# A change to a kernel

A Trainium2 kernel in raw Bass. Each change is traced through the code before it is run; then its result is given, and at the end why.

## The inputs

The reference program's inputs, by name, type and shape:

~~~text
x: float32 [4096, 128]
adj: float32 [4096, 4096]
L0_gnn_W: float32 [128, 128]
L0_gnn_B: float32 [128]
L1_gnn_gat_W: float32 [3, 128, 128]
L1_gnn_gat_a: float32 [3, 256, 1]
L1_gnn_edge_Wih: float32 [384, 128]
L1_gnn_edge_Whh: float32 [384, 128]
L1_gnn_edge_bih: float32 [384]
L1_gnn_edge_bhh: float32 [384]
L1_gnn_node_Wih: float32 [384, 128]
L1_gnn_node_Whh: float32 [384, 128]
L1_gnn_node_bih: float32 [384]
L1_gnn_node_bhh: float32 [384]
~~~

## The kernel

This version passes the check below. Parts that the changes do not touch are left out, as marked.

~~~python
from contextlib import ExitStack
import concourse.bass as bass
from concourse import mybir
F32 = mybir.dt.float32
BF16 = mybir.dt.bfloat16
FP8 = mybir.dt.float8e4
U32 = mybir.dt.uint32
I32 = mybir.dt.int32
U8 = mybir.dt.uint8
ALU = mybir.AluOpType
ACT = mybir.ActivationFunctionType
AX = mybir.AxisListType.X
P = 128
# ... lines 14 to 19 left out
CHUNKS = 5
# ... lines 21 to 29 left out
REC = 4
RECS = REC * CHUNKS + 1
# ... lines 32 to 36 left out
WIDTH, GROUPS, WIDE = 512, 4, 32
# ... lines 38 to 77 left out
def build(nc, d, out):
# ... lines 79 to 84 left out
    with root:
# ... lines 86 to 94 left out
        m["ident"] = m["eye"][:, 0:P]
# ... lines 96 to 104 left out
        m["before"] = sb("before", [P, P], F32)
# ... lines 106 to 110 left out
        m["rec_all"] = sb("rec_all", [P, NT, RECS], F32)
        m["bm"] = sb("bm", [P, NT, 2], F32)
        m["last"] = sb("last", [P, NT, SEG], F32)
# ... lines 114 to 163 left out
def constants(nc, ctx, sb, sem, m, bufs, d):
# ... lines 165 to 184 left out
    def _(pool):
# ... lines 186 to 198 left out
        pool.memset(m["ident"][:, :], 0.0).then_inc(s_fill, 1)
        pool.wait_ge(s_fill, 1)
        for t, op, fill in (("ident", ALU.not_equal, 1.0), ("identb", ALU.not_equal, 1.0),
# ... lines 202 to 240 left out
def load_diagonal(sp, m, bufs, adj_d, t):
    diagonal = adj_d.rearrange("a b -> (a b)")[bass.ds(t * P * (N + 1), P, step=N + 1)]
    sp.dma_start(m["rec_all"][:, t, RECS - 1:RECS], diagonal.unsqueeze(1), allow_slow_non_contiguous=True)\
# ... lines 244 to 258 left out
def extract(nc, ctx, sb, ps, sem, m, bufs, d, table_d, padded_d, msg_d):
    FOUR = 4
# ... lines 261 to 311 left out
    names = ("s_off", "s_wt", "s_mid", "s_dist", "s_scan", "s_sign", "s_turn", "s_mask", "s_cnt", "s_base", "s_pay",
             "s_edge", "s_idx", "s_q", "s_sq", "s_exp", "s_prod", "s_sum", "s_dg", "s_kept", "s_neg", "s_var", "s_rs",
             "s_shift", "s_h", "s_ht", "s_htc", "s_v", "s_chain")
    (s_off, s_wt, s_mid, s_dist, s_scan, s_sign, s_turn, s_mask, s_cnt, s_base, s_pay,
     s_edge, s_idx, s_q, s_sq, s_exp, s_prod, s_sum, s_dg, s_kept, s_neg, s_var, s_rs,
# ... lines 317 to 375 left out
    def _(pool):
# ... lines 377 to 383 left out
            pool.tensor_copy(m["last"][:, bass.ds(t, 1), :], pay[:, b, VAL + 7:VAL + CAND:8].unsqueeze(1))\
                .then_inc(s_kept, 1)
        def windows(t, b):
# ... lines 387 to 389 left out
            for v in range(WINDOWS):
                side = v // (WINDOWS // 2)
                c = v - side
                last = pool.tensor_scalar(S[:, b, v, :], m["iota"][:, side * HALF:(side + 1) * HALF],
                                          m["rec_all"][:, t, RROW * CHUNKS + c:RROW * CHUNKS + c + 1],
                                          wt[:, b, c:c + 1], ALU.is_equal, ALU.mult)
            last.then_inc(s_prod, 1)
        def power(t, b):
            pool.wait_ge(s_var, t + 1)
# ... lines 399 to 438 left out
    def _(dve):
# ... lines 440 to 446 left out
        def windows(t, b):
            for v in range(WINDOWS):
                side = v // (WINDOWS // 2)
                c = v - side
                last = dve.tensor_scalar(S[:, b, v, :], m["iota"][:, side * HALF:(side + 1) * HALF],
                                         m["rec_all"][:, t, RROW * CHUNKS + c:RROW * CHUNKS + c + 1],
# ... lines 453 to 465 left out
        def step(t, b, h):
# ... lines 467 to 471 left out
            if packed:
                record = m["rec_all"][:, t - 1, :]
                groups = m["rec_all"][:, t - 1, 0:REC * CHUNKS].rearrange("p (g c) -> p g c", c=CHUNKS)
# ... lines 475 to 531 left out
            if packed:
# ... lines 533 to 537 left out
                ch.mark(dve.tensor_scalar(z[:, a, :], record[:, RVAL * CHUNKS:RECS], TINY, None, ALU.max))
# ... lines 539 to 593 left out
        ch.link(dve.tensor_reduce(bad[:, 3, :], m["last"][:, :, :], AX, ALU.max))
# ... lines 595 to 605 left out
    def _(act):
# ... lines 607 to 627 left out
        def diagonal(t, b):
# ... lines 629 to 632 left out
            act.activation(SD[:, b, :], m["ident"][:, :], ACT.Copy, scale=wt[:, b, CHUNKS:CHUNKS + 1])\
                .then_inc(s_dg, 1)
        def spread_of(t, b):
# ... lines 636 to 642 left out
            act.activation(junk[:, :], psY[:, b, 0:P], ACT.Square, bias=negm[:, b:b + 1], scale=1.0 / ROOT,
                           accum_out=rstd[:, b:b + 1]).then_inc(s_var, 1)
# ... lines 645 to 656 left out
        def step(t, b, h):
# ... lines 658 to 660 left out
            elif scanned:
                sign(t, b, 0)
                keep(t - 1, 3)
            elif not over(t, NT + 1):
# ... lines 665 to 700 left out
    def _(pe):
        pe.wait_ge(s_w0, 64)
        for k in range(HEADS):
            pe.transpose(psH[:, k * P:(k + 1) * P], gw[:, k, :], m["ident"][:, :])
        pe.transpose(pa, a6, m["ident"][0:2 * HEADS, 0:2 * HEADS]).then_inc(s_at, 1)
# ... lines 706 to 719 left out
        for g in range(NG):
# ... lines 721 to 724 left out
            for j in range(FOUR):
                last = pe.transpose(psE[:, g % 2, j * P:(j + 1) * P], x_group(m, g)[:, j, :], m["ident"][:, :])
# ... lines 727 to 770 left out
        def turn_h(t, b):
            pe.wait_ge(s_h, t + 1)
            pe.transpose(psH[:, 0:P], hrow[:, b, :], m["ident"][:, :]).then_inc(s_ht, 1)
# ... lines 774 to 817 left out
def first_norm_dense(nc, root, ctx, sb, ps, sem, m, d, table_d, padded_d):
    FOUR = 4
# ... lines 820 to 832 left out
    s_var, s_sd = sem("s_var_fd", ctx), sem("s_sd_fd", ctx)
# ... lines 834 to 850 left out
    psM = ps("psM_fd", [P, 2, FOUR, P], F32, ctx)
# ... lines 852 to 913 left out
    def _(pool):
# ... lines 915 to 919 left out
        def power(g, b, h):
            pool.wait_ge(s_var, g + 1)
# ... lines 922 to 931 left out
    def _(act):
# ... lines 933 to 938 left out
        def copy(g, b, h):
            act.wait_ge(s_ht, g + 1)
            act.sem_inc(s_ga, 1)
            act.activation(hT[:, bass.ds(g * FOUR, FOUR), :], psM[:, b, :, :], ACT.Copy).then_inc(s_htc, 1)
        all_groups(act, copy)
    @block.tensor
    def _(pe):
        pe.wait_ge(s_w0, 32)
        def product(g, b, h):
# ... lines 948 to 951 left out
            for j in range(FOUR):
                last = pe.matmul(psM[:, b, j, :], yb[:, b, j, :], w["W0"][:, :], start=True, stop=True)
# ... lines 954 to 956 left out
        for i in range(4):
            for g in range(3):
                pe.transpose(pw[:, i, g * P:(g + 1) * P], raw[:, i, g, :], m["ident"][:, :])
        for k in range(HEADS):
            pe.transpose(pg[:, k * P:(k + 1) * P], w["gatW"][:, k, :], m["ident"][:, :])
        pe.transpose(pa, a6[:, :], m["ident"][0:2 * HEADS, 0:2 * HEADS]).then_inc(s_t, 1)
# ... lines 963 to 969 left out
        def turn(g, b):
# ... lines 971 to 974 left out
            for j in range(FOUR):
                last = pe.transpose(psM[:, b, j, :], H[:, g * FOUR + j, :], m["ident"][:, :])
# ... lines 977 to 990 left out
        pe.transpose(pg[:, 3 * P:3 * P + 8], bsum[:, :], m["ident"][0:8, 0:8]).then_inc(s_b8, 1)
    @block.vector
    def _(dve):
# ... lines 994 to 1007 left out
        def rows(g, b, h, last_one=False):
# ... lines 1009 to 1013 left out
            ch.mark(dve.tensor_tensor(four, psM[:, b, :, :], four, ALU.add))
# ... lines 1015 to 1025 left out
            dve.tensor_scalar(w["rstd"][:, bass.ds(g * FOUR, FOUR)], mv[:, :, 1], EPS, None, ALU.add)\
                .then_inc(s_var, 1)
# ... lines 1028 to 1088 left out
class Gru:
    def __init__(self, tag, ctx, place, ps, sem, m, w, hb, supT, s_h, s_supc):
# ... lines 1091 to 1105 left out
        self.psH, self.psN = bank[:, 0, :], bank[:, 1, :]
# ... lines 1107 to 1110 left out
        self.s_nsc = sem("s_nsc" + tag, ctx)
# ... lines 1112 to 1116 left out
        self.s_var = sem("s_var3" + tag, ctx)
        self.s_root = sem("s_root" + tag, ctx)
        self.s_out = sem("s_rows" + tag, ctx)
    def turn_h(self, pe, t, b, landed):
        pe.wait_ge(self.s_h[b], landed)
        if not (isinstance(t, int) and t < 1):
            pe.wait_ge(self.s_nsc, t)
        pe.sem_inc(self.s_gt, 1)
        pe.transpose(self.psH, self.hb[:, b, :], self.m["ident"][:, :]).then_inc(self.s_ht, 1)
# ... lines 1126 to 1129 left out
    def support(self, pe, t, b):
# ... lines 1131 to 1133 left out
        for k in range(HEADS):
            last = pe.matmul(self.psN, self.w["gatW"][:, k, :], self.supT[:, b, k + 1, :],
                             start=(k == 0), stop=(k == HEADS - 1))
        last.then_inc(self.s_ns, 1)
    def copy_support(self, act, t, b):
        act.wait_ge(self.s_ns, t + 1)
        act.sem_inc(self.s_ga, 1)
        act.activation(self.nsT[:, b, :], self.psN, ACT.Copy, scale=1.0 / HEADS).then_inc(self.s_nsc, 1)
# ... lines 1142 to 1149 left out
            pe.matmul(psG[:, j, 0:2 * P], self.hT[:, b, :], w["hh"][:, j, 0:2 * P], start=False, stop=False)
            pe.matmul(psG[:, j, 3 * P:4 * P], self.hT[:, b, :], w["hh"][:, j, 2 * P:3 * P],
                      start=False, stop=False)
    def from_supports(self, pe, t, b):
        pe.wait_ge(self.s_nsc, t + 1)
        pe.sem_inc(self.s_gt, 1)
        for j in range(2):
            last = pe.matmul(self.psG[:, b, j, 0:3 * P], self.nsT[:, b, :] if j else self.supT[:, b, 0, :],
                             self.w["ih"][:, j, :], start=False, stop=True)
        last.then_inc(self.s_gru, 1)
    def tanh_rz(self, act, t, b):
        act.wait_ge(self.s_gru, t + 1)
        act.sem_inc(self.s_ga, 1)
        act.activation(self.g1[:, b, :, :], self.psG[:, b, :, 0:2 * P], ACT.Tanh, scale=0.5).then_inc(self.s_g1, 1)
    def tanh_n(self, act, t, b):
        act.wait_ge(self.s_nn, t + 1)
        act.sem_inc(self.s_ga, 1)
        act.activation(self.nt[:, b, :, :], self.nn[:, b, :, :], ACT.Tanh).then_inc(self.s_nt, 1)
    def n_input(self, dve, ch, t, b, part):
        nn, psG = self.nn[:, b], self.psG[:, b]
        if part == 0:
            dve.wait_ge(self.s_g1, t + 1)
            dve.sem_inc(self.s_gv, 1)
            ch.mark(dve.scalar_tensor_tensor(nn[:, :, :], self.g1[:, b, :, 0:P], 1.0, psG[:, :, 3 * P:4 * P],
                                             ALU.add, ALU.mult))
        elif part == 1:
            ch.wait()
            dve.scalar_tensor_tensor(nn[:, :, :], nn[:, :, :], 0.5, psG[:, :, 2 * P:3 * P],
                                     ALU.mult, ALU.add).then_inc(self.s_nn, 1)
    def blend(self, dve, ch, t, b, landed, part):
        m, w, hb = self.m, self.w, self.hb
        g1, nt, df, oo, st, mv = self.g1[:, b], self.nt[:, b], self.df, self.oo, self.st, self.mv[:, b, :]
        if part == 0:
            dve.wait_ge(self.s_nt, t + 1)
            dve.wait_ge(self.s_h[b], landed)
            dve.sem_inc(self.s_gv, 1)
            ch.mark(dve.tensor_tensor(df[:, :, :], spread(hb[:, b, :], 1, [P, 2, P]), nt[:, :, :], ALU.subtract))
            return
        ch.wait()
        if part == 1:
            ch.mark(dve.scalar_tensor_tensor(df[:, :, :], g1[:, :, P:2 * P], 1.0, df[:, :, :], ALU.add, ALU.mult))
        elif part == 2:
            ch.mark(dve.scalar_tensor_tensor(df[:, :, :], df[:, :, :], 0.5, nt[:, :, :], ALU.mult, ALU.add))
        elif part == 3:
            ch.mark(dve.tensor_tensor(oo[:, :], df[:, 0, :], df[:, 1, :], ALU.add))
        elif part == 4:
            ch.mark(dve.scalar_tensor_tensor(w["H"][:, t, :], oo[:, :], m["rec_all"][:, t, RECS - 1:RECS],
                                             hb[:, b, :], ALU.mult, ALU.add))
        elif part == 5:
            dve.sem_inc(self.s_res, 1)
            ch.mark(dve.bn_stats(st[:, :], w["H"][:, t, :]))
        elif part == 6:
            ch.mark(dve.bn_aggr(mv, st[:, :]))
        elif part == 7:
            dve.tensor_scalar(self.root[:, b, :], mv[:, 1:2], EPS, None, ALU.add).then_inc(self.s_var, 1)
    def power(self, pool, t, b):
        pool.wait_ge(self.s_var, t + 1)
        pool.sem_inc(self.s_gp, 1)
        pool.tensor_tensor(self.root[:, b, :], self.root[:, b, :], self.m["power"][:, 0:1], ALU.pow)\
            .then_inc(self.s_root, 1)
    def normalise(self, dve, t, b):
        dve.wait_ge(self.s_root, t + 1)
        dve.sem_inc(self.s_gv, 1)
        dve.tensor_scalar(self.w["H"][:, t, :], self.w["H"][:, t, :], self.mv[:, b, 0:1], self.root[:, b, :],
                          ALU.subtract, ALU.mult).then_inc(self.s_out, 1)
def second_layer(nc, ctx, sb, ps, sem, m, w, table_d, padded_d, out):
    e = edge_tables(sb, ctx)
    TPR = NT // ROUNDS
    SUB = WIDTH // P
    U, comb = m["U"], m["comb"]
    cnt = sb("cnt_all", [P, NT], F32, ctx)
    slots = sb("slots", [P, NT, CHUNKS], F32, ctx)
    lg = sb("lg", [P, ROUNDS, TPR, HEADS], F32, ctx)
    lk = sb("lk", [P, NT, HEADS], F32, ctx)
    none = sb("none_key", [P, NT, CHUNKS], F32, ctx)
    raw, bi, bh, bsum = w["raw"], w["bi"], w["bh"], w["bsum"]
    place = carve(m["maskT"][:, :, :].rearrange("p a b -> p (a b)"))
    K4 = HEADS + 1
    C = CHUNKS
    GB = 8
# ... lines 1230 to 1237 stand in the diff
        return [(k, o) for o in offsets for k in range(len(batches)) if begin[k] + o == t]
    G = place(GB, C, ROW)
    R = place(4, WINDOWS, HALF)
    S = place(3, WINDOWS, K4 * HALF)
    Q = [place(EDGES // 2).bitcast(BF16) for _ in range(3)]
    EO = place(2, C, HEADS * SLOTS)
    L = place(2, HEADS, SLOTS)
    E = place(2, HEADS, SLOTS)
    mrd = place(2, 2 * HEADS)
    rest = place(2, 2 * HEADS)
    parts = [place(3 * HEADS).bitcast(BF16).rearrange("p (j y) -> p j y", y=2 * HEADS) for _ in range(2)]
    den = place(2, HEADS)
    me = place(C, 2 * HEADS)
    le = place(2, C * HEADS)
    pe3 = place(2, C * HEADS)
    vr = place(2, C * HEADS)
    coef = place(2, C * HEADS)
    supT = place(3, K4, WIDE)
    nsT = place(WIDE)
    gr = place(2, WIDE)
    gz = place(2, WIDE)
    hn = place(2, WIDE)
    nn = place(2, WIDE)
    nt = place(2, WIDE)
    df = place(2, WIDE)
    both = place(WIDE)
    total = place(WIDE)
    oT = place(WIDE)
    st = place(BATCH, 6)
    mv = place(4, 2 * BATCH).rearrange("p b (t y) -> p b t y", y=2)
    rt = place(4, BATCH)
    shift = place(4, BATCH)
    H, hT = w["H"], m["yT"]
    psS = ps("psS", [P, 2 * K4 * HALF], F32, ctx)
    psL = ps("psL3", [P, 512], F32, ctx)
    psM = ps("psM3", [P, 512], F32, ctx)
    psN = ps("psN3", [P, WIDE], F32, ctx)
    psR = ps("psR3", [P, WIDE], F32, ctx)
    psZ = ps("psZ3", [P, WIDE], F32, ctx)
# ... lines 1277 to 1282 stand in the diff
        sem(n, ctx) for n in ("s_ch3", "s_l", "s_e", "s_logit", "s_raw1", "s_raw2", "s_wc", "s_bias", "s_bt", "s_bias8",
                              "s_idx_all", "s_mid_all"))
    s_back = [sem(f"s_back{i}", ctx) for i in range(2)]
    s_gath = [sem(f"s_gath3{q}", ctx) for q in range(GB)]
    names = ("s_hot", "s_eo", "s_l", "s_lgt", "s_p", "s_pn", "s_me", "s_mr", "s_le", "s_pe", "s_cf", "s_s0", "s_sup",
             "s_supc", "s_dist", "s_near", "s_stored", "s_ch4")
    (s_hot, s_eo, s_l, s_lgt, s_p, s_pn, s_me, s_mr, s_le, s_pe, s_cf, s_s0, s_sup,
     s_supc, s_dist, s_near, s_stored, s_ch) = (sem(n + "3", ctx) for n in names)
    names = ("s_ns", "s_nsc", "s_r", "s_z", "s_in", "s_hn", "s_gr", "s_gz", "s_hnb", "s_na", "s_nn", "s_nt", "s_ee",
             "s_o", "s_tr", "s_fin", "s_var", "s_root", "s_shift", "s_rows")
    (s_ns, s_nsc, s_r, s_z, s_in, s_hn, s_gr, s_gz, s_hnb, s_na, s_nn, s_nt, s_ee,
     s_o, s_tr, s_fin, s_var, s_root, s_shift, s_rows) = (sem(n + "4", ctx) for n in names)
    block = ctx.enter_context(nc.Block())
    def value(t, c):
        return m["rec_all"][:, t, RVAL * C + c:RVAL * C + c + 1]
    def chunk_of(v):
        return v if v < SIDE else v - 1
    def landed(t):
        return 16 * C * (t // GB + 1)
    def nth(k, j):
        return 2 * k + j + 1
    def h_of(k):
        a, n = batches[k]
        return hT[:, a:a + n, :].rearrange("p t i -> p (t i)")
    def width(k):
        return batches[k][1] * P
    @block.sync
    def _(sp):
        table = table_d.rearrange("(t p) c -> p t c", p=P)
        def load_h(k):
            a, n = batches[k]
            sp.wait_ge(s_hot, min(a + 3, NT))
            if k >= 2:
                sp.wait_ge(s_back[k % 2], 16 * (k // 2))
            sp.dma_start(H[:, a:a + n, :], table[:, a:a + n, 0:P]).then_inc(s_back[k % 2], 16)
        def store(k):
            a, n = batches[k]
            sp.wait_ge(s_rows, k + 1)
            sp.dma_start(out[a * P:(a + n) * P, :].rearrange("(t p) c -> p t c", p=P),
                         H[:, a:a + n, :]).then_inc(s_stored, 16)
        for r in range(ROUNDS):
            sp.wait_ge(s_e, r + 1)
            tiles = slice(r * TPR, (r + 1) * TPR)
            sp.dma_start(table[:, tiles, P:P + HEADS], lk[:, tiles, :],
                         allow_slow_non_contiguous=True).then_inc(s_out, 16)
        sp.wait_ge(s_l2, ROUNDS)
        for k in range(len(batches)):
            load_h(k)
            if k >= 4:
                store(k - 4)
        for k in range(len(batches) - 4, len(batches)):
            store(k)
        sp.wait_ge(s_stored, 16 * len(batches))
    @block.gpsimd
    def _(pool):
        AHEAD = 6
        def gather(t):
            if t >= GB:
                pool.wait_ge(s_sup, t - GB + 1)
                pool.wait_ge(s_le, t - GB + 1)
            for c in range(C):
                pool.indirect_dma_start(G[:, t % GB, c, :], None, padded_d[:, :],
                                        bass.IndirectOffsetOnAxis(ap=e["idx"][:, t, c:c + 1], axis=0))\
                    .then_inc(s_gath[t % GB], 16)
        def power(k):
            n = batches[k][1]
            pool.wait_ge(s_var, k + 1)
            pool.tensor_tensor(rt[:, k % 4, 0:n], rt[:, k % 4, 0:n], m["power"][:, 0:n], ALU.pow)\
                .then_inc(s_root, 1)
        pool.wait_ge(s_at, 1)
        pool.wait_ge(s_out, 16 * ROUNDS)
        for t in range(LAST + AHEAD):
            for k, _ in stages(t - AHEAD, 8):
                power(k)
            if t < NT:
                gather(t)
    @block.vector
    def _(dve):
        ch = Chain(dve, s_ch)
        by_head = [P, HEADS, SLOTS]
# ... lines 1363 to 1380 left out
        def softmax(t, part):
            b = t % 2
            if part == 0:
                dve.wait_ge(s_l, t + 1)
                ch.mark(dve.tensor_tensor(L[:, b, :, :],
                                          psL[:, 0:HEADS * SLOTS].rearrange("p (k s) -> p k s", s=SLOTS),
                                          spread(e["nb"][:, t, :], 1, by_head), ALU.add))
            elif part == 1:
                ch.wait()
                ch.mark(dve.tensor_reduce(mrd[:, b, 0:HEADS], L[:, b, :, :], AX, ALU.max))
            elif part == 2:
# ... lines 1392 to 1394 left out
            elif part == 3:
                dve.wait_ge(s_p, t + 1)
                ch.mark(dve.tensor_reduce(den[:, b, :], E[:, b, :, :], AX, ALU.add))
            elif part == 4:
                ch.wait()
                ch.mark(dve.reciprocal(mrd[:, b, HEADS:2 * HEADS], den[:, b, :]))
        def split(t, part):
# ... lines 1402 to 1406 left out
                ch.mark(dve.tensor_copy(parts[b][:, 0, :], mrd[:, b, :]))
            elif part == 1:
                ch.mark(dve.tensor_tensor(rest[:, b, :], mrd[:, b, :], parts[b][:, 0, :], ALU.subtract))
            elif part == 2:
                ch.mark(dve.tensor_copy(parts[b][:, 1, :], rest[:, b, :]))
            elif part == 3:
                dve.tensor_tensor(parts[b][:, 2, :], rest[:, b, :], parts[b][:, 1, :], ALU.subtract)\
                    .then_inc(s_pn, 1)
        def edges_of(x, b):
            return x[:, b, :].rearrange("p (c k) -> p c k", k=HEADS)
        def coefficients(t, part):
            b = t % 2
            if part == 0:
                dve.wait_ge(s_me, t + 1)
                dve.tensor_reduce(me[:, :, :], psM[:, 0:C * 6 * HEADS].rearrange("p (c j y) -> p c y j", j=3,
                                                                                 y=2 * HEADS), AX, ALU.add)\
                    .then_inc(s_mr, 1)
            elif part == 1:
                dve.wait_ge(s_mr, t + 1)
                dve.tensor_tensor(edges_of(le, b), G[:, t % GB, :, P:ROW], me[:, :, 0:HEADS], ALU.subtract)\
                    .then_inc(s_le, 1)
            elif part == 2:
                ch.mark(dve.tensor_tensor(edges_of(vr, b), me[:, :, HEADS:2 * HEADS],
                                          spread(m["rec_all"][:, t, RVAL * C:(RVAL + 1) * C], 2, [P, C, HEADS]),
                                          ALU.mult))
            elif part == 3:
                dve.wait_ge(s_pe, t + 1)
                ch.wait()
                ch.mark(dve.tensor_tensor(coef[:, b, :], pe3[:, b, :], vr[:, b, :], ALU.mult))
            elif part == 4:
                if t >= 3:
                    dve.wait_ge(s_sup, t - 2)
                ch.wait()
                shape = [P, SIDE, HEADS, HALF]
                for side in range(2):
                    first = side * SIDE
                    last = dve.tensor_tensor(
                        S[:, t % 3, first:first + SIDE, HALF:K4 * HALF].rearrange("p v (k i) -> p v k i", i=HALF),
                        spread(R[:, t % 4, first:first + SIDE, :], 2, shape),
                        spread(edges_of(coef, b)[:, chunk_of(first):chunk_of(first) + SIDE, :], 3, shape), ALU.mult)
                last.then_inc(s_cf, 1)
        def candidate(k, j, part):
            n = width(k)
            if part == 0:
                dve.wait_ge(s_gr, nth(k, j))
                dve.wait_ge(s_hnb, nth(k, j))
                if k:
                    dve.wait_ge(s_nt, nth(k - 1, j))
                dve.scalar_tensor_tensor(nn[:, j, 0:n], gr[:, j, 0:n], 1.0, hn[:, j, 0:n], ALU.add, ALU.mult)\
                    .then_inc(s_na, 1)
            else:
                dve.wait_ge(s_na, nth(k, j))
                dve.wait_ge(s_in, nth(k, j))
                dve.tensor_tensor(nn[:, j, 0:n], nn[:, j, 0:n], psI[:, 0:n], ALU.add).then_inc(s_nn, 1)
        def blend(k, j, part):
            n = width(k)
            if part == 0:
                dve.wait_ge(s_nt, nth(k, j))
                ch.mark(dve.tensor_tensor(df[:, j, 0:n], h_of(k), nt[:, j, 0:n], ALU.subtract))
            else:
                dve.wait_ge(s_gz, nth(k, j))
                ch.wait()
                dve.scalar_tensor_tensor(df[:, j, 0:n], gz[:, j, 0:n], 1.0, df[:, j, 0:n], ALU.add, ALU.mult)\
                    .then_inc(s_ee, 1)
        def collect(k, part):
            n = width(k)
            if part == 0:
                ch.mark(dve.tensor_tensor(total[:, 0:n], nt[:, 0, 0:n], nt[:, 1, 0:n], ALU.add))
            elif part == 1:
                dve.wait_ge(s_ee, nth(k, 1))
                ch.mark(dve.tensor_tensor(both[:, 0:n], df[:, 0, 0:n], df[:, 1, 0:n], ALU.add))
            else:
                if k:
                    dve.wait_ge(s_tr, k)
                ch.wait()
                dve.scalar_tensor_tensor(oT[:, 0:n], both[:, 0:n], 0.5, total[:, 0:n], ALU.mult, ALU.add)\
                    .then_inc(s_o, 1)
        def rows_of(k, i, part):
            a, n = batches[k]
            h = H[:, a + i, :]
# ... lines 1487 to 1493 stand in the diff
                ch.wait()
                ch.mark(dve.bn_stats(st[:, i, :], h))
            else:
                ch.wait()
                ch.mark(dve.bn_aggr(mv[:, k % 4, i, :], st[:, i, :]))
        def pair(k, first):
            a, n = batches[k]
            here = range(first, min(first + 2, n))
            for part in range(3):
                for i in here:
                    rows_of(k, i, part)
            if first + 2 >= n and here:
                ch.wait()
                dve.tensor_scalar(rt[:, k % 4, 0:n], mv[:, k % 4, 0:n, 1], EPS, None, ALU.add).then_inc(s_var, 1)
        def shifts(k):
            n = batches[k][1]
            dve.wait_ge(s_root, k + 1)
            if k >= 4:
                dve.wait_ge(s_rows, k - 3)
# ... lines 1513 to 1519 stand in the diff
                    candidate(k, 0, 0)
                    yield
                    candidate(k, 0, 1)
                    yield
                elif o == 3:
                    candidate(k, 1, 0)
                    yield
                elif o == 4:
                    candidate(k, 1, 1)
                    yield
                    blend(k, 0, 0)
                    yield
                    blend(k, 0, 1)
                    yield
                elif o == 5:
                    blend(k, 1, 0)
                    yield
                    blend(k, 1, 1)
                    yield
                    collect(k, 0)
                    yield
                    collect(k, 1)
                    yield
                    collect(k, 2)
                    yield
                elif o == 6:
                    pair(k, 0)
                    yield
                elif o == 7:
                    pair(k, 2)
                    yield
        def step(t):
            now, after, second = t < NT, t < NT - 1, 1 <= t <= NT
            work = gru(t)
            if now:
                softmax(t, 0)
            if after:
                one_hot(t + 1)
            if now:
                softmax(t, 1)
            if after:
                edge_logits(t + 1)
            if now:
                softmax(t, 2)
            next(work, None)
            next(work, None)
            if second:
                coefficients(t - 1, 0)
            if now:
                softmax(t, 3)
            next(work, None)
            if now:
                softmax(t, 4)
            if second:
                coefficients(t - 1, 1)
                coefficients(t - 1, 2)
            if now:
                split(t, 0)
            next(work, None)
            if now:
                split(t, 1)
            if second:
                coefficients(t - 1, 3)
            if now:
                split(t, 2)
                near_edges(t)
                split(t, 3)
            if second:
                coefficients(t - 1, 4)
            for _ in work:
                pass
        def record(at):
            return m["rec_all"][:, :, at * CHUNKS:(at + 1) * CHUNKS]
        def node_logits(r):
            dve.wait_ge(s_l2, r + 1)
            ch.link(dve.tensor_copy(lg[:, r, :, :].rearrange("p (q s) k -> p s q k", s=SUB), rows_l[r]))
            dve.scalar_tensor_tensor(lk[:, r * TPR:(r + 1) * TPR, :], lg[:, r, :, :], 0.2, lg[:, r, :, :],
                                     ALU.mult, ALU.max).then_inc(s_e, 1)
        def tables():
            bm = m["bm"]
# ... lines 1600 to 1631 left out
            node_logits(r)
        tables()
        one_hot(0)
        weights()
        edge_logits(0)
        for t in range(LAST + 1):
            step(t)
    @block.scalar
    def _(act):
        def distances(t):
            if t >= 3:
                act.wait_ge(s_me, t - 2)
            act.activation(Q[t % 3][:, :], m["iota"][:, :], ACT.Abs, bias=e["mid"][:, t:t + 1]).then_inc(s_dist, 1)
        def node_sum(t):
            act.wait_ge(s_hot, t + 1)
            if t >= 3:
                act.wait_ge(s_sup, t - 2)
            for v in range(WINDOWS):
                last = act.activation(S[:, t % 3, v, 0:HALF], R[:, t % 4, v, :], ACT.Copy,
                                      scale=value(t, chunk_of(v)))
            last.then_inc(s_s0, 1)
        def keep_sums(t):
            k = batch_of[t]
            at = (t - batches[k][0]) * P
            act.wait_ge(s_sup, t + 1)
            if k >= 3:
                act.wait_ge(s_z, nth(k - 3, 1))
            act.activation(supT[:, k % 3, :, at:at + P].rearrange("p k (s i) -> p s k i", i=HALF),
                           psS[:, :].rearrange("p (s k i) -> p s k i", k=K4, i=HALF), ACT.Copy).then_inc(s_supc, 1)
        def bias(j, g):
            return w["bias8"][:, j, g:g + 1]
        def keep_support(k):
            n = width(k)
            act.wait_ge(s_ns, k + 1)
            if k:
                act.wait_ge(s_z, nth(k - 1, 1))
            act.activation(nsT[:, 0:n], psN[:, 0:n], ACT.Copy, scale=1.0 / HEADS).then_inc(s_nsc, 1)
        def reset_gate(k, j):
            n = width(k)
            act.wait_ge(s_r, nth(k, j))
            if k == 0:
                act.wait_ge(s_b8, 1)
            if k:
                act.wait_ge(s_na, nth(k - 1, j))
            act.activation(gr[:, j, 0:n], psR[:, 0:n], ACT.Tanh, bias=bias(j, 0), scale=0.5).then_inc(s_gr, 1)
        def from_state(k, j):
            n = width(k)
            act.wait_ge(s_hn, nth(k, j))
            if k:
                act.wait_ge(s_na, nth(k - 1, j))
            act.activation(hn[:, j, 0:n], psH[:, 0:n], ACT.Identity, bias=bias(j, 3), scale=0.5).then_inc(s_hnb, 1)
        def update_gate(k, j):
            n = width(k)
            act.wait_ge(s_z, nth(k, j))
            if k:
                act.wait_ge(s_ee, nth(k - 1, j))
            act.activation(gz[:, j, 0:n], psZ[:, 0:n], ACT.Tanh, bias=bias(j, 1), scale=0.5).then_inc(s_gz, 1)
        def new_state(k, j):
            n = width(k)
            act.wait_ge(s_nn, nth(k, j))
            if k:
                act.wait_ge(s_o, k)
            act.activation(nt[:, j, 0:n], nn[:, j, 0:n], ACT.Tanh, bias=bias(j, 2)).then_inc(s_nt, 1)
        def normalise(k):
            a, n = batches[k]
            act.wait_ge(s_shift, k + 1)
            for i in range(n):
                last = act.activation(H[:, a + i, :], H[:, a + i, :], ACT.Identity, bias=shift[:, k % 4, i:i + 1],
                                      scale=rt[:, k % 4, i:i + 1])
            last.then_inc(s_rows, 1)
        def step(t):
            if t < NT:
                act.wait_ge(s_lgt, t + 1)
                act.activation(E[:, t % 2, :, :], L[:, t % 2, :, :], ACT.Exp).then_inc(s_p, 1)
            if 3 <= t < NT + 3:
                keep_sums(t - 3)
            if 1 <= t <= NT:
                b = (t - 1) % 2
                act.wait_ge(s_le, t)
                act.activation(pe3[:, b, :], le[:, b, :], ACT.Exp).then_inc(s_pe, 1)
# ... lines 1712 to 1718 stand in the diff
                    keep_support(k)
                    reset_gate(k, 0)
                elif o == 1:
                    from_state(k, 0)
                    update_gate(k, 0)
                elif o == 2:
                    reset_gate(k, 1)
                    from_state(k, 1)
                    new_state(k, 0)
                elif o == 3:
                    update_gate(k, 1)
                elif o == 4:
                    new_state(k, 1)
        act.wait_ge(s_of, 1)
        distances(0)
        for t in range(LAST + 2):
            step(t)
    @block.tensor
    def _(pe):
        def row_logits(t):
            pe.wait_ge(s_eo, t + 1)
            pe.wait_ge(s_hot, t + 1)
            if t >= 1:
                pe.wait_ge(s_lgt, t)
            for v in range(WINDOWS):
                side = v // SIDE
                last = pe.matmul(psL[side * HALF:(side + 1) * HALF, 0:HEADS * SLOTS], R[:, t % 4, v, :],
                                 EO[:, t % 2, chunk_of(v), :], start=(v % SIDE == 0), stop=(v % SIDE == SIDE - 1))
            last.then_inc(s_l, 1)
        def weighted_sums(t):
            pe.wait_ge(s_cf, t + 1)
            pe.wait_ge(s_s0, t + 1)
            if t >= 1:
                pe.wait_ge(s_supc, t)
            wide = K4 * HALF
            for v in range(WINDOWS):
                side = v // SIDE
                last = pe.matmul(psS[:, side * wide:(side + 1) * wide], G[:, t % GB, chunk_of(v), 0:P],
                                 S[:, t % 3, v, :], start=(v % SIDE == 0), stop=(v % SIDE == SIDE - 1))
            last.then_inc(s_sup, 1)
        def to_edges(t):
            pe.wait_ge(s_pn, t + 1)
            pe.wait_ge(s_near, t + 1)
            if t >= 1:
                pe.wait_ge(s_mr, t)
            y = 6 * HEADS
            for c in range(C):
                last = pe.matmul(psM[:, c * y:(c + 1) * y], Q[t % 3][:, c * P:(c + 1) * P],
                                 parts[t % 2][:, :, :].rearrange("p j y -> p (j y)"), start=True, stop=True)
            last.then_inc(s_me, 1)
        def gate(psum, k, j, g, of_h, of_x, done):
            n = width(k)
            x = nsT[:, 0:n] if j else supT[:, k % 3, 0, 0:n]
            if of_h:
                last = pe.matmul(psum[:, 0:n], w["hh"][:, j, g * P:(g + 1) * P], h_of(k), start=True, stop=not of_x)
            if of_x:
                last = pe.matmul(psum[:, 0:n], w["ih"][:, j, g * P:(g + 1) * P], x, start=not of_h, stop=True)
            last.then_inc(done, 1)
        def support(k):
            n = width(k)
# ... lines 1779 to 1785 stand in the diff
                                 start=(i == 0), stop=(i == HEADS - 1))
            last.then_inc(s_ns, 1)
        def reset_gate(k, j):
            if nth(k, j) > 1:
                pe.wait_ge(s_gr, nth(k, j) - 1)
            if j:
                pe.wait_ge(s_nsc, k + 1)
            gate(psR, k, j, 0, True, True, s_r)
        def update_gate(k, j):
            if nth(k, j) > 1:
                pe.wait_ge(s_gz, nth(k, j) - 1)
            gate(psZ, k, j, 1, True, True, s_z)
        def from_state(k, j):
            if nth(k, j) > 1:
                pe.wait_ge(s_hnb, nth(k, j) - 1)
            gate(psH, k, j, 2, True, False, s_hn)
        def from_input(k, j):
            if nth(k, j) > 1:
                pe.wait_ge(s_nn, nth(k, j) - 1)
# ... lines 1805 to 1816 stand in the diff
                row_logits(t)
            if 3 <= t < NT + 3:
# ... lines 1819 to 1825 stand in the diff
                    support(k)
                    reset_gate(k, 0)
                elif o == 1:
                    from_state(k, 0)
                    from_input(k, 0)
                    update_gate(k, 0)
                elif o == 2:
                    reset_gate(k, 1)
                    from_state(k, 1)
                else:
                    from_input(k, 1)
                    update_gate(k, 1)
        for r in range(ROUNDS):
            for s in range(SUB):
                last = pe.matmul(rows_l[r][:, s, :, :].rearrange("p q k -> p (q k)"), U[:, r, s * P:(s + 1) * P],
                                 comb[:, :, :].rearrange("p q k -> p (q k)"), start=True, stop=True)
            last.then_inc(s_l2, 1)
        for n, s in ((0, s_wt1), (2, s_wt2)):
            if n:
                pe.wait_ge(s_wc, 1)
            for i in range(2):
                for g in range(3):
                    last = pe.transpose(psW[:, i, g * P:(g + 1) * P], raw[:, n + i, g, :], m["ident"][:, :])
            last.then_inc(s, 1)
        pe.wait_ge(s_bias, 1)
        pe.transpose(pbias, bsum[0:8, :], m["ident"][0:8, 0:8]).then_inc(s_bt, 1)
        for t in range(LAST + 1):
            step(t)
def tile_by_tile(eng, step):
    step(0)
    with eng.Fori(1, NT) as t:
        step(t)
class DenseSum:
    def __init__(self, tag, ctx, place, ps, sem, m, s_ga, s_gt):
        self.m, self.s_ga, self.s_gt = m, s_ga, s_gt
        self.T = place(4, P)
        self.psT = ps("psT_" + tag, [P, 4, P], F32, ctx)
        self.s_turned = sem("s_turned_" + tag, ctx)
        self.s_copied = sem("s_copied_" + tag, ctx)
    def turn(self, pe, src, n, multiply):
        for c in range(NT // 4):
            for j in range(4):
                at = (4 * c + j) * P
                last = pe.transpose(self.psT[:, j, :], src[:, at:at + P], self.m["ident"][:, :])
            last.then_inc(self.s_turned, 1)
            pe.wait_ge(self.s_copied, n * (NT // 4) + c + 1)
            pe.sem_inc(self.s_gt, 1)
            for j in range(4):
                last = multiply(4 * c + j, self.T[:, j, :], c + j == 0, 4 * c + j == NT - 1)
        return last
    def copy(self, act, n):
        for c in range(NT // 4):
            act.wait_ge(self.s_turned, n * (NT // 4) + c + 1)
            act.sem_inc(self.s_ga, 1)
            act.activation(self.T[:, :, :], self.psT[:, :, :], ACT.Copy).then_inc(self.s_copied, 1)
def weights_dense(nc, ctx, sb, ps, sem, m, x_d, adj_d):
    place = carve(m["maskT"][:, :, :].rearrange("p a b -> p (a b)"))
    A, B, X = place(N), place(N), place(NT, P)
    s_x, s_a, s_q, s_e, s_wt, s_sum, s_y, s_ch = (
        sem(n + "_wd", ctx) for n in ("x", "a", "q", "e", "wt", "sum", "y", "ch"))
    s_gv, s_gp, s_ga, s_gt, s_gs = m["gates"]
    ds = DenseSum("wd", ctx, place, ps, sem, m, s_ga, s_gt)
    psY = ps("psY_d", [P, 512], F32, ctx)
    block = ctx.enter_context(nc.Block())
    @block.gpsimd
    def _(pool):
        pool.dma_start(X[:, :, :], x_d.rearrange("(t p) c -> p t c", p=P)).then_inc(s_x, 16)
    @block.sync
    def _(sp):
        def load(t):
            if not isinstance(t, int):
                sp.wait_ge(s_y, t)
                sp.sem_inc(s_gs, 1)
            sp.dma_start(A[:, :], adj_d[bass.ds(t * P, P), :]).then_inc(s_a, 16)
        tile_by_tile(sp, load)
    @block.vector
    def _(dve):
        ch = Chain(dve, s_ch)
        def weigh(t):
            ch.restart()
# ... lines 1906 to 1940 left out
def logits_dense(nc, ctx, sb, ps, sem, m, w, adj_d, logit_d):
# ... lines 1942 to 1992 left out
    def _(pe):
        def step(t):
# ... lines 1995 to 2004 left out
            pe.transpose(psR[0:K2, 0:P], l6[:, :], m["ident"][:, :]).then_inc(s_t, 1)
# ... lines 2006 to 2131 left out
~~~

## The check

Each version is built for the chip and then run in the instruction-level simulator with its race detector on. The run must end, and the outputs must be finite and agree with the reference within bounds. A version can fail by a data race, a semaphore race, a deadlock, NaN or inf, wrong values, a read of memory that it has not written, or a refusal by the build. The simulator fills memory that was never written with NaN and refuses most reads of bytes that still belong to an earlier tile.

## Change 1, to the kernel above

~~~diff
--- before.py
+++ after.py
@@ -1230,8 +1230,8 @@
     SIDE = WINDOWS // 2
     BATCH = 4
     WIDE = BATCH * P
-    batches = [(4 * k, 4) for k in range(7)] + [(28, 2), (30, 2)]
-    begin = [4 * k + 7 for k in range(9)]
+    batches = [(0, 2), (2, 3), (5, 3)] + [(4 * k, 4) for k in range(2, 7)] + [(28, 2), (30, 2)]
+    begin = [a + n + 3 for a, n in batches]
     LAST = begin[-1] + 12
     batch_of = {a + i: k for k, (a, n) in enumerate(batches) for i in range(n)}
     def stages(t, *offsets):
@@ -1277,6 +1277,8 @@
     psW = ps("psW", [P, 2, WIDE], F32, ctx)
     psI, psH = psW[:, 0, :], psW[:, 1, :]
     pbias = psN[:, 0:8]
+    LATE = len(batches) - 4
+    rows_at = [psN] * LATE + [psL, psM] * 2
     rows_l = [bank[:, 0:SUB * GROUPS * HEADS].rearrange("p (s q k) -> p s q k", q=GROUPS, k=HEADS)
               for bank in (psR, psZ)]
     s_c3, s_l2, s_e, s_out, s_wt1, s_wt2, s_wc, s_bias, s_bt, s_b8, s_at, s_of = (
@@ -1487,7 +1489,7 @@
             if part == 0:
                 dve.wait_ge(s_tr, k + 1)
                 dve.wait_ge(s_back[k % 2], 16 * (k // 2 + 1))
-                last = dve.scalar_tensor_tensor(h, psN[:, i * P:(i + 1) * P], m["rec_all"][:, a + i, RECS - 1:RECS], h,
+                last = dve.scalar_tensor_tensor(h, rows_at[k][:, i * P:(i + 1) * P], m["rec_all"][:, a + i, RECS - 1:RECS], h,
                                                 ALU.mult, ALU.add)
                 ch.mark(last)
             elif part == 1:
@@ -1513,7 +1515,7 @@
             dve.scalar_tensor_tensor(shift[:, k % 4, 0:n], mv[:, k % 4, 0:n, 0], -1.0, rt[:, k % 4, 0:n],
                                      ALU.mult, ALU.mult).then_inc(s_shift, 1)
         def gru(t):
-            for k, o in stages(t, 12, 2, 3, 4, 5, 6, 7):
+            for k, o in stages(t, 12, 7, 6, 5, 4, 3, 2):
                 if o == 12:
                     shifts(k)
                 elif o == 2:
@@ -1712,7 +1714,7 @@
                 node_sum(t - 1)
             if t < NT - 1:
                 distances(t + 1)
-            for k, o in stages(t, 13, 0, 1, 2, 3, 4):
+            for k, o in stages(t, 13, 4, 3, 2, 1, 0):
                 if o == 13:
                     normalise(k)
                 elif o == 0:
@@ -1779,7 +1781,9 @@
             pe.wait_ge(s_supc, batches[k][0] + batches[k][1])
             if k == 0:
                 pe.wait_ge(s_b8, 1)
-            if k >= 2:
+            if k:
+                pe.wait_ge(s_nsc, k)
+            if 2 <= k < LATE + 2:
                 pe.wait_ge(s_var, k - 1)
             for i in range(HEADS):
                 last = pe.matmul(psN[:, 0:n], w["gatW"][:, i, :], supT[:, k % 3, i + 1, 0:n],
@@ -1805,12 +1809,12 @@
             gate(psI, k, j, 2, False, True, s_in)
         def turn_rows(k):
             pe.wait_ge(s_o, k + 1)
-            if k + 1 < len(batches):
+            if k < LATE:
                 pe.wait_ge(s_nsc, k + 2)
-            else:
-                pe.wait_ge(s_var, k)
+            elif k >= LATE + 2:
+                pe.wait_ge(s_var, k - 1)
             for i in range(batches[k][1]):
-                last = pe.transpose(psN[:, i * P:(i + 1) * P], oT[:, i * P:(i + 1) * P], m["ident"][:, :])
+                last = pe.transpose(rows_at[k][:, i * P:(i + 1) * P], oT[:, i * P:(i + 1) * P], m["ident"][:, :])
             last.then_inc(s_tr, 1)
         def step(t):
             if t < NT:
@@ -1819,7 +1823,7 @@
                 weighted_sums(t - 3)
             if 1 <= t <= NT:
                 to_edges(t - 1)
-            for k, o in stages(t, 6, 0, 1, 2, 3):
+            for k, o in stages(t, 6, 3, 2, 1, 0):
                 if o == 6:
                     turn_rows(k)
                 elif o == 0:
~~~

### Trace

1. Hunks in diff order.
- Batches go from nine to ten, with `begin[k] = a+n+3`. This touches every `stages` call, `supT` (k%3), `mv`/`rt`/`shift` (k%4) and `s_back`.
- `LATE` and `rows_at` are new: bank psN, psL or psM for the turned rows.
- `rows_of` reads `rows_at[k]`.
- The DVE `gru` order of offsets becomes 12,7,6,5,4,3,2.
- The ACT order becomes 13,4,3,2,1,0.
- `support` adds a wait on `s_nsc` and bounds the `s_var` wait.
- `turn_rows` changes its waits and its target bank.
- The PE order becomes 6,3,2,1,0.

2. Numbers. The batches end at 32, so NT = 32. They are (0,2),(2,3),(5,3),(8,4),(12,4),(16,4),(20,4),(24,4),(28,2),(30,2). `begin` = 5,8,11,15,19,23,27,31,33,35 and LAST = 47. `LATE` = 6, so k=0..5 use psN, 6 and 8 use psL, 7 and 9 use psM. The spacings are 3,3,4,4,4,4,4,2,2. Two or three batches now share a step, which is new.

3. Are the inputs ready at offset 0? `keep_sums(t-3)` precedes the stages on ACT. Tile a+n-1 is kept at step a+n+2, before `begin`. `supT` slots: tile 30 (k=9, slot 0) is kept at ACT step 33 and waits `s_z >= nth(6,1)=14`, produced at PE step 27+3=30. Tile 8 (k=3) at step 11 needs batch 0's `s_z`, from PE step 8. Both are met.

4. psN reuse. `turn_rows(0)` at step 11 waits `s_nsc >= 2`, from `keep_support(1)` at step 8. `support(2)`, also at step 11 but after it in PE order, waits `s_var >= 1`. With n=2, `pair(0,0)` gives that at DVE step 11. The empty `pair(0,2)` is stopped by `and here`. `turn_rows(5)` is at 29, between `support(6)` at 27 and `support(7)` at 31, and the latter waits `s_var >= 6`. `support(8)` and `support(9)` need no `s_var`, because no later rows use psN; `pe.wait_ge(s_nsc, k)` orders them after `keep_support`.

5. psL and psM. Do rows overwrite live logits? `turn_rows(6)` at PE step 33 waits `s_o >= 7`, from `collect(6,2)` at DVE step 32. The last psL read, `softmax(31,0)`, is at DVE step 31, with chain waits between. psM is last read by `coefficients(31,0)` at step 32, while `turn_rows(7)` waits for `s_o >= 8` from step 36. k=8 waits `s_var >= 7` and k=9 waits `s_var >= 8`, the previous user of each bank. The width is at most 4*128 = 512 fp32, one 2 KiB bank, as the Trainium skill's "PSUM — Partial Sum Buffer" page sets. These accesses are legal and ordered.

6. Four-deep `rt`. k=9 writes slot 1 at DVE step 41. `normalise(5)` reads it at ACT step 36. The DVE has by then passed `s_nt` for `nth(9,1)`, issued at ACT step 39 behind it; the skill's tensor page calls ACT strict FIFO. k=8 writes slot 0 at 39 and `normalise(4)` is at 32. No fault found here.

7. Do counters keep their order when batches share a step? `s_r` is raised by (k,0) at offset 0 and (k,1) at offset 2. At spacing 2 both (k,1) and (k+1,0) fall in one step, and offset 2 runs first. `s_in`, `s_z`, `s_nn` and `s_nt` work out the same way. So the reversed order keeps `nth` truthful.

8. Early waits that reach into another engine's later step, spacing 3: `new_state(1,0)` at ACT step 10 waits `s_o >= 1`, from `collect(0,2)` at DVE step 10. ACT has already issued that step's `s_p` and `s_pe`, so the DVE gets there. At step 11, PE's `turn_rows(0)` precedes everything that `pair(0,0)` could hold up.

9. Spacing 2, batches 7 and 8. ACT step 33 `keep_support(8)` waits `s_z >= 16` from PE step 34. PE step 34 first runs `weighted_sums(31)`, needing `s_supc >= 31`, which ACT step 33's `keep_sums(30)` gave before its stages. Then `from_input(7,1)` needs `s_nn` 15, from DVE 33. It advances. PE step 34 `from_input(8,0)` waits `s_nn >= 16`, from `candidate(7,1,1)` at DVE step 35. In that step the DVE has only `shifts(5)` ahead, whose `s_root` and `s_rows >= 2` are reachable. It also advances. `new_state(8,0)` at ACT 35 waits `s_o >= 8`, from DVE 36, where offset 5 comes before offset 3; its inputs exist.

10. Batches 8 and 9, with batch 7 still behind. PE step 36 has offset 3 for k=8 (33+3), then offset 1 for k=9 (35+1): `from_state(9,0)`, then `from_input(9,0)`. That executes `pe.wait_ge(s_nn, nth(k, j) - 1)` with nth(9,0)=19, so `s_nn >= 18`. The 18th increment is `candidate(8,1,1)`, at offset 4: DVE step 33+4=37. Through DVE step 36 there are 16 increments from batches 0..7 and one from (8,0), so 17.

11. What does DVE step 37 run before it? The order is 12,7,6,5,4,3,2. Offsets 12 and 7 would need begins 25 and 30: none. Offset 6 needs begin 31: k=7. `pair(7,0)` calls `rows_of(7,0,0)`, whose first line is `dve.wait_ge(s_tr, k + 1)`, so `s_tr >= 8`. Only after it yields does offset 4 for k=8 come.

12. Who gives the eighth `s_tr`? Only `turn_rows(7)`, at offset 6: PE step 31+6=37. PE is in step 36, held at `from_input(9,0)`. `turn_rows(0..6)` have given 7. So PE waits for `s_nn` 18, DVE waits for `s_tr` 8, and each increment stands behind the other's wait on its own in-order stream. No other engine raises either semaphore.

13. Could this pattern occur earlier? It needs batch k+1 at offset 1 waiting on batch k's offset 4, with batch k-1 at offset 6 in that DVE step, which means spacings of 2 and 2. Only 31,33,35 has them. For `from_input(8,0)` the matching DVE step 35 has no begin of 29.

14. Weighing. The riskiest new PSUM accesses are closed by `s_o`, `s_var` and `s_nsc`, and the printed lines show no earlier race. The cycle in steps 10 to 12 depends on no timing and is met on every schedule. The forecast is that the run stops with PE at `from_input(9,0)` and DVE at `pair(7,0)`, a deadlock.

Verdict before the run: it deadlocks (chance of passing: 4 in 100).

### Result

The version deadlocked.

~~~text
DeadlockException: Deadlock detected!
simulate(): machine quiescent with 28 timeline(s) still parked — deadlock:
  Core 0: DVE waits for PE, PE waits for DVE.
  The program has branches, so an instruction said to be still to come may never run.
  Core 0: DVE is stuck at I-1
~~~

## Trying a fix

Steps 10 to 12 found it: the message's "DVE waits for PE, PE waits for DVE" is `pair(7,0)` wanting `s_tr >= 8` against `from_input(9,0)` wanting `s_nn >= 18`. "DVE is stuck at I-1" matches the former. Offset 4 must precede offset 6.

~~~diff
--- before.py
+++ after.py
@@ -1516,5 +1516,5 @@
                                      ALU.mult, ALU.mult).then_inc(s_shift, 1)
         def gru(t):
-            for k, o in stages(t, 12, 7, 6, 5, 4, 3, 2):
+            for k, o in stages(t, 12, 7, 5, 4, 6, 3, 2):
                 if o == 12:
                     shifts(k)
~~~

At DVE step 37 `candidate(8,1,1)` needs only `s_na` 18 and `s_in` 18, both already reachable, so PE leaves step 36 and runs `turn_rows(7)`. Only steps 37 and 39 change order; counters and `begin` stay. `blend(8,0,1)` also moves earlier, which only helps `update_gate(9,0)` on ACT. Recounting steps 31 to 41 finds no further cycle. A race hidden by the deadlock, or in left-out lines, remains the risk. Chance of passing: 83 in 100.

The patched version passed the check.

The run confirms the reorder; the patched version was not run on a chip. It cures the fault: the awaited `s_nn` no longer stands behind `s_tr`. It gives up only the place of `pair` ahead of `candidate` and `blend` at DVE steps 37 and 39. "Offset 4 must precede offset 6" is too strong: by the counts a wider last spacing would also do. "I-1" names no instruction, so it matches nothing.

## Why change 1 failed

The deciding rule comes from the code: each engine's stream runs in order, so an increment must not stand behind a wait that the other engine can meet only after its own wait for that increment. The original kernel kept begins 4 apart, so `turn_rows` of batch k-1 preceded `from_input` of batch k+1. A chip would hang as well (not run); the Trainium skill's page on hangs lists unsatisfiable semaphore waits as a cause.

The trace in hindsight. The forecast was right, by the real cause. Steps 10 to 12 decided it, and their counts hold when recounted.

Step 2 is false in "Two or three batches now share a step, which is new": with begins 4 apart, DVE offsets 6 and 2 already met, such as step 13 for batches 0 and 1. Only three in one step is new.

Step 5 leaned on "chain waits between", from the `Chain` class, whose lines are left out.

The pass of the patched version supports the claims in steps 4 to 6 that the bank and slot reuse is ordered, in the simulator only; on a chip this is not run.

To carry over. When batches of a software pipeline are moved closer together, or the order of stages within a step is changed, check each engine's order against the others at each combination of spacings that occurs: list, for each wait, the increment it needs and every wait ahead of that increment.
